# A change to a kernel

A Trainium2 kernel in Tile for eight cores. Each change is traced through the code before it is run; then its result is given, and at the end why.

## The inputs

From the reference program:

~~~python
kernel_name = 'mk_xattn_ffn_d1_seqx_r4_dd884b'
~~~

The reference program's inputs, by name, type and shape, before any split over the cores:

~~~text
x: bfloat16 [16, 100, 256]
ctx_1024: bfloat16 [16, 361, 256]
mask_Bx1x1xS2_ff1: bfloat16 [16, 1, 1, 361]
L0_xattn_wq: bfloat16 [256, 256]
L0_xattn_bq: bfloat16 [256]
L0_xattn_wk: bfloat16 [256, 256]
L0_xattn_bk: bfloat16 [256]
L0_xattn_wv: bfloat16 [256, 256]
L0_xattn_bv: bfloat16 [256]
L0_xattn_wo: bfloat16 [256, 256]
L0_xattn_bo: bfloat16 [256]
L0_ffn_norm_g: bfloat16 [256]
L0_ffn_norm_b: bfloat16 [256]
L0_ffn_slot_g: bfloat16 [256]
L0_ffn_slot_b: bfloat16 [256]
L0_ffn_scale: bfloat16 [1]
L0_ffn_slot_embeds: bfloat16 [16, 64, 256]
L0_ffn_Wg: bfloat16 [16, 256, 512]
L0_ffn_bg: bfloat16 [16, 512]
L0_ffn_Wu: bfloat16 [16, 256, 512]
L0_ffn_bu: bfloat16 [16, 512]
L0_ffn_Wd: bfloat16 [16, 512, 256]
L0_ffn_bd: bfloat16 [16, 256]
~~~

## The kernel

This version passes the check below. Lines that stand in the diff are not repeated here, as marked.

~~~python
from concourse import mybir, bass
from concourse.masks import make_identity
from concourse.libnrt import (
    PhysicalAddress,
    get_dma_mask_from_physical,
    logical_to_physical_core_id,
)
BF = mybir.dt.bfloat16
F32 = mybir.dt.float32
I32 = mybir.dt.int32
ACT = mybir.ActivationFunctionType
ALU = mybir.AluOpType
AX = mybir.AxisListType
ENG = mybir.EngineType
CORES = ("core_a", "core_b", "hbm")
def input_shard_spec():
    return {
# ... lines 18 to 29 stand in the diff
    x, ctx, mask = ins["x"], ins["ctx_1024"], ins["mask_Bx1x1xS2_ff1"]
# ... lines 31 to 112 stand in the diff
        xn2 = cp.tile([N, B, D], BF, name="xn2")
        xhT = cp.tile([128, B, 2, N], BF, name="xhT")
        Ebn = cp.tile([N, E, B, SL], BF, name="Ebn")
        rs_ = cp.tile([N, B, 2], F32, name="rs_")
# ... lines 117 to 129 stand in the diff
            nc.vector.tensor_scalar(out=vv[:P, :n], in0=mv[:P, :n, 1], scalar1=eps_a, scalar2=eps_b, op0=ALU.mult, op1=ALU.add)
            nc.gpsimd.tensor_tensor(out=rs[:P, :n], in0=vv[:P, :n], in1=nhalf[:P, :n], op=ALU.pow)
# ... lines 132 to 141 stand in the diff
            def logits(self, m):
                b, hf = self.b, self.hf
# ... lines 144 to 151 stand in the diff
                nc.tensor.matmul(self.lt, ident[:], self.nmx[:].rearrange("p (t o) -> p t o", o=1).broadcast_to([128, 4, N]),
                                 start=False, stop=True, skip_group_check=True)
                self.DT = rp.tile([128, 4, N], BF, name="DT", bufs=4)
                nc.scalar.activation(out=self.DT[:], in_=self.lt, func=ACT.Exp)
            def norm(self):
                cs = rp.tile([128, 4], F32, name="cs")
                cr = rp.tile([128, 4], F32, name="cr")
                nc.vector.tensor_reduce(out=cs[:], in_=self.DT[:], axis=AX.X, op=ALU.add)
                nc.vector.reciprocal(cr[:], cs[:])
                nc.vector.tensor_tensor(out=self.DT[:], in0=self.DT[:], in1=cr[:].rearrange("p (t o) -> p t o", o=1).broadcast_to([128, 4, N]), op=ALU.mult)
            def flip(self, m, eng):
                for t in range(4):
                    nc.tensor.transpose(m[:N, t * 128:(t + 1) * 128], self.DT[:, t, :], ident[:])
                self.Dn = rp.tile([N, 512], BF, name="Dn", bufs=4)
                eng(self.Dn[:], m[:N, 0:512])
            def slots(self, m, k, eng):
                b, hf = self.b, self.hf
                nc.tensor.matmul(m[:], xn2[:, b, k * 128:(k + 1) * 128], self.Dn[:], start=True, stop=True)
                dst = sT[:, k, hf * 8:hf * 8 + 8, b * SL:(b + 1) * SL]
                src = m[:].rearrange("p (e s) -> p e s", e=8)
                if eng is nc.scalar:
# ... lines 173 to 276 stand in the diff
                        nc.vector.tensor_tensor(out=dg[:], in0=ident[:N, 0:N].rearrange("p (o q) -> p o q", o=1).broadcast_to([N, 8, N]),
                                                in1=nm[:, gg * 8:gg * 8 + 8].rearrange("p (h o) -> p h o", o=1).broadcast_to([N, 8, N]), op=ALU.mult)
                        for t, (k0, kn) in enumerate(KT):
                            s = s_tile()
                            for r in range(2):
                                nc.tensor.matmul(s[:kn, r, 0:4 * N], KTt[64 * r:64 * r + 64, b, gg, k0:k0 + kn],
                                                 qbd[64 * r:64 * r + 64, gg, b, :, :], start=True, stop=False)
# ... lines 284 to 297 stand in the diff
                nc.vector.tensor_tensor(out=on[:, b, :].rearrange("p (h c) -> p h c", h=H), in0=ov[:, :, 0:HD],
                                        in1=rz[:].rearrange("p (h o) -> p h o", o=1).broadcast_to([N, H, HD]), op=ALU.mult)
            def wo(b):
                m = m_tile(BF)
                mo = m[:].rearrange("p (k c) -> p k c", k=2)
                for k in range(2):
                    nc.tensor.transpose(mo[:, k, 0:N], on[:, b, k * 128:(k + 1) * 128], ident[:N, :N])
                vcopy(ot[:, b, :, :], mo[:, :, 0:N])
                m = m_tile()
                for k in range(2):
                    nc.tensor.matmul(m[:N, 0:D], ot[:, b, k, :], w_sb["wo"][:, k, :], start=k == 0, stop=False)
                nc.tensor.matmul(m[:N, 0:D], ones_row[:, 0:N], rows[:, 3, :], start=False, stop=True)
                nc.vector.tensor_tensor(out=x1[:, b, :], in0=m[:N, 0:D], in1=x_sb[:, b, :], op=ALU.add)
            def ln2(b):
                mv, rs = ln_stats(x1[:, b:b + 1, :], 1, 1.0 + EPS, EPS * EPS, f"x1{b}")
                ln_apply(nc.vector, xn2[:, b, :], x1[:, b, :], mv, rs, 0, N)
                m = m_tile(BF)
# ... lines 315 to 404 stand in the diff
                pu = m_tile()
                for c in range(4):
                    for k in range(2):
                        nc.tensor.matmul(pg[:, c * 128:(c + 1) * 128], wg_sb[e][:, k, c * 128:(c + 1) * 128], sT[:, k, e, :], start=k == 0, stop=k == 1)
                for c in range(4):
                    for k in range(2):
                        nc.tensor.matmul(pu[:, c * 128:(c + 1) * 128], wu_sb[e][:, k, c * 128:(c + 1) * 128], sT[:, k, e, :], start=k == 0, stop=k == 1)
                ga[e] = rp.tile([128, 4, 128], BF, name="ga", bufs=3)
                hT[e] = rp.tile([128, 4, 128], BF, name="hT", bufs=3)
                for c in range(4):
                    nc.scalar.activation(out=ga[e][:, c, :], in_=pg[:, c * 128:(c + 1) * 128], func=ACT.Gelu, bias=bcol[:, e * 4 + c:e * 4 + c + 1])
                for c in range(4):
                    nc.vector.scalar_tensor_tensor(out=hT[e][:, c, :], in0=pu[:, c * 128:(c + 1) * 128], scalar=bcol[:, 64 + e * 4 + c:64 + e * 4 + c + 1],
                                                   in1=ga[e][:, c, :], op0=ALU.add, op1=ALU.mult)
            def down(e):
                po = m_tile()
                for c in range(4):
                    nc.tensor.matmul(po[:, 0:D], hT[e][:, c, :], wd_sb[e][:, c, :], start=c == 0, stop=c == 3)
                eo[e] = rp.tile([128, D], BF, name="eo", bufs=4)
                nc.vector.tensor_tensor(out=eo[e][:], in0=po[:, 0:D], in1=bd_bc[:, e, :], op=ALU.add)
# ... lines 425 to 453 stand in the diff
            nc.vector.reciprocal(ry[:], ry[:])
            for b in range(B):
                nc.vector.scalar_tensor_tensor(out=mine[:, b, :], in0=y[:N, b, 0:D], scalar=ry[:, b:b + 1], in1=x1[:, b, :], op0=ALU.mult, op1=ALU.add)
        ov = out[:, :, :].rearrange("(r b) n d -> n r b d", b=B)
        with tc.collective(replica_groups=[list(range(8))], shared_outs=[every[:]], sems=1) as cc:
            (recv,) = cc.sems
            for arm in tc.SwitchCoreId([ENG.Pool], n=256):
                rank = arm.logical % 8
                base = arm.logical - rank
                phys = [logical_to_physical_core_id(base + r, arm.node_id_4) for r in range(8)]
                masks = [get_dma_mask_from_physical(p, phys[0]) for p in phys]
                if rank:
                    pa = PhysicalAddress.from_phys(phys[0])
                    cc.remote_dma(every[:, rank, :], mine[:].rearrange("p b d -> p (b d)"), remote_sem=recv,
                                  pid=pa.pnc, routing_id=pa.rid, dma_engine_mask=masks[rank])
                else:
                    cc.wait_entry_barrier(synchronizes=[every[:]])
                    cc.wait_inc(recv, sum(bin(m).count("1") for m in masks[1:]), acquire=[every[:]])
        nc.sync.dma_start(out=ov[:, 0, :, :], in_=mine[:])
        nc.sync.dma_start(out=ov[:, 1:8, :, :], in_=every[:, 1:8, :].rearrange("p r (b d) -> p r b d", b=B))
~~~

## The check

Each version is built for the chip and then run in the instruction-level simulator with its race detector on. The run must end, and the outputs must be finite and agree with the reference within bounds. A version can fail by a data race, a semaphore race, a deadlock, NaN or inf, wrong values, a read of memory that it has not written, or a refusal by the build. The simulator fills memory that was never written with NaN and refuses most reads of bytes that still belong to an earlier tile. Tile gives a tile its slot at its first write; tiles of one tag take their slots in the order in which the code first writes them, while other ready work may be reordered; a deadlock over slots is found when the kernel is built.

## Change 1, to the kernel above

~~~diff
--- before.py
+++ after.py
@@ -18,12 +18,14 @@
         "x": (CORES, None, None),
         "ctx_1024": (CORES, None, None),
         "mask_Bx1x1xS2_ff1": (CORES, None, None, None),
+        "L0_ffn_slot_embeds": (CORES, None, None),
     }
 B, N, D, S2, H, HD = 2, 100, 256, 361, 16, 16
 E, SL, F = 16, 64, 512
 KT = [(0, 128), (128, 128), (256, 105)]
 EPS = 1e-5
 LIM = 280.0
+NW = 14
 def kernel(tc, ins, outs):
     nc = tc.nc
     out = outs[0]
@@ -31,82 +33,82 @@
     g = lambda n: ins["L0_" + n]
     with tc.sbuf_pool(name="cst", bufs=1) as cp, tc.sbuf_pool(name="rot", bufs=2) as rp:
         ident = cp.tile([128, 128], BF, name="ident")
-        make_identity(nc, ident[:])
+        with tc.high_priority():
+            make_identity(nc, ident[:])
+        ones = cp.tile([128, 128], BF, name="ones")
+        nc.vector.memset(ones[:], 1.0)
+        ones_row = ones[0:1, :]
+        nhalf = cp.tile([128, 2], F32, name="nhalf")
+        nc.vector.memset(nhalf[:], -0.5)
+        warm = cp.tile([1, 2], F32, name="warm")
+        mrow = cp.tile([1, B, 384], BF, name="mrow")
+        nc.vector.memset(mrow[:, :, S2:], 0.0)
         x_sb = cp.tile([N, B, D], BF, name="x_sb")
         ctx_sb = cp.tile([128, B, 3, D], BF, name="ctx_sb")
         w_sb = {nm: cp.tile([128, 2, D], BF, name=nm + "_sb") for nm in ("wk", "wq", "wv", "wo")}
+        se_sb = cp.tile([128, 1, D], BF, name="se_sb")
+        rows = cp.tile([1, 4, D], BF, name="rows")
+        vrow = cp.tile([8, 128], BF, name="vrow")
+        sc_row = cp.tile([1, 1], BF, name="sc_row")
+        brow = cp.tile([128, 128], BF, name="brow")
+        row = lambda nm: g(nm)[:].rearrange("(o d) -> o d", o=1)
         def ld_w(nm):
             nc.sync.dma_start(out=w_sb[nm][:], in_=g("xattn_" + nm)[:, :].rearrange("(k p) d -> p k d", p=128))
         def ld_ctx(b):
             nc.sync.dma_start(out=ctx_sb[:, b, 0:2, :], in_=ctx[b, 0:256, :].rearrange("(t p) d -> p t d", p=128))
-        def ld_ctx_tail(b):
-            nc.scalar.dma_start(out=ctx_sb[0:105, b, 2, :], in_=ctx[b, 256:361, :])
-        rows = cp.tile([1, 4, D], BF, name="rows")
-        mrow = cp.tile([B, S2], BF, name="mrow")
-        mbc = cp.tile([128, B, S2], BF, name="mbc")
-        row = lambda nm: g(nm)[:].rearrange("(o d) -> o d", o=1)
         nc.sync.dma_start(out=x_sb[:], in_=x[:, :, :].rearrange("b n d -> n b d"))
         ld_ctx(0)
-        ld_ctx_tail(0)
+        nc.scalar.dma_start(out=ctx_sb[0:105, 0, 2, :], in_=ctx[0, 256:361, :])
         ld_w("wk")
         nc.scalar.dma_start(out=rows[:, 0, :], in_=row("xattn_bk"))
+        ld_w("wq")
+        nc.scalar.dma_start(out=mrow[:, :, 0:S2], in_=mask[:, :, 0, :].rearrange("b o s -> o b s"))
         nc.scalar.dma_start(out=rows[:, 1, :], in_=row("xattn_bq"))
-        ld_w("wq")
-        nc.scalar.dma_start(out=mrow[:], in_=mask[:, 0, 0, :])
-        nc.scalar.dma_start(out=mbc[:], in_=mask[:, :, 0, :].rearrange("b o s -> o b s").broadcast_to([128, B, S2]))
+        nc.sync.dma_start(out=se_sb[:, 0, :], in_=g("ffn_slot_embeds")[:, :, :].rearrange("e s d -> (e s) d"))
         ld_w("wv")
-        nc.scalar.dma_start(out=rows[:, 2, :], in_=row("xattn_bv"))
         ld_ctx(1)
-        ld_ctx_tail(1)
+        nc.sync.dma_start(out=ctx_sb[0:105, 1, 2, :], in_=ctx[1, 256:361, :])
         ld_w("wo")
-        nc.scalar.dma_start(out=rows[:, 3, :], in_=row("xattn_bo"))
-        vrow = cp.tile([16, 128], BF, name="vrow")
-        for i, nm in enumerate(["ffn_norm_g", "ffn_norm_b", "ffn_slot_g", "ffn_slot_b"]):
+        for i, nm in enumerate(["ffn_slot_g", "ffn_slot_b", "ffn_norm_g", "ffn_norm_b"]):
             nc.gpsimd.dma_start(out=vrow[2 * i:2 * i + 2, :], in_=g(nm)[:].rearrange("(k p) -> k p", p=128))
-        sc_row = cp.tile([1, 1], BF, name="sc_row")
         nc.gpsimd.dma_start(out=sc_row[:], in_=g("ffn_scale")[:].rearrange("(o d) -> o d", o=1))
-        brow = cp.tile([128, 128], BF, name="brow")
+        nc.gpsimd.dma_start(out=rows[:, 2, :], in_=row("xattn_bv"))
+        nc.gpsimd.dma_start(out=rows[:, 3, :], in_=row("xattn_bo"))
         nc.gpsimd.dma_start(out=brow[0:64, :], in_=g("ffn_bg")[:, :].rearrange("e (c p) -> (e c) p", p=128))
         nc.gpsimd.dma_start(out=brow[64:128, :], in_=g("ffn_bu")[:, :].rearrange("e (c p) -> (e c) p", p=128))
-        se_sb = cp.tile([128, 8, D], BF, name="se_sb")
-        nc.sync.dma_start(out=se_sb[:], in_=g("ffn_slot_embeds")[:, :, :].rearrange("e s d -> (e s) d").rearrange("(t p) d -> p t d", p=128))
         bd_bc = cp.tile([128, E, D], BF, name="bd_bc")
         wg_sb, wu_sb, wd_sb = [], [], []
-        for e in range(E):
-            t1 = cp.tile([128, 2, F], BF, tag="wg", bufs=13, name="wg")
-            t2 = cp.tile([128, 2, F], BF, tag="wu", bufs=13, name="wu")
-            t3 = cp.tile([128, 4, D], BF, tag="wd", bufs=13, name="wd")
-            nc.sync.dma_start(out=t1[:], in_=g("ffn_Wg")[e].rearrange("(k p) f -> p k f", p=128))
-            nc.sync.dma_start(out=t2[:], in_=g("ffn_Wu")[e].rearrange("(k p) f -> p k f", p=128))
-            nc.sync.dma_start(out=t3[:], in_=g("ffn_Wd")[e].rearrange("(c p) o -> p c o", p=128))
-            wg_sb.append(t1); wu_sb.append(t2); wd_sb.append(t3)
-            if e in (1, 3, 5, 7):
-                q = 2 * (e - 1)
-                nc.sync.dma_start(out=bd_bc[:, q:q + 4, :], in_=g("ffn_bd")[q:q + 4, :].rearrange("(o e) d -> o e d", o=1).broadcast_to([128, 4, D]))
-        ones = cp.tile([128, 128], BF, name="ones")
-        nc.vector.memset(ones[:], 1.0)
-        ones_row = ones[0:1, :]
-        nhalf = cp.tile([128, 8], F32, name="nhalf")
-        nc.vector.memset(nhalf[:], -0.5)
+        def ld_experts():
+            for e in range(E):
+                t1 = cp.tile([128, 2, F], BF, tag="wg", bufs=NW, name="wg")
+                t2 = cp.tile([128, 2, F], BF, tag="wu", bufs=NW, name="wu")
+                t3 = cp.tile([128, 4, D], BF, tag="wd", bufs=NW, name="wd")
+                if e == 0:
+                    nc.vector.memset(t1[:, 0, 0:1], 0.0)
+                nc.sync.dma_start(out=t1[:], in_=g("ffn_Wg")[e].rearrange("(k p) f -> p k f", p=128))
+                nc.sync.dma_start(out=t2[:], in_=g("ffn_Wu")[e].rearrange("(k p) f -> p k f", p=128))
+                nc.sync.dma_start(out=t3[:], in_=g("ffn_Wd")[e].rearrange("(c p) o -> p c o", p=128))
+                wg_sb.append(t1); wu_sb.append(t2); wd_sb.append(t3)
+                if e in (1, 3, 5, 7):
+                    q = 2 * (e - 1)
+                    nc.sync.dma_start(out=bd_bc[:, q:q + 4, :], in_=g("ffn_bd")[q:q + 4, :].rearrange("(o e) d -> o e d", o=1).broadcast_to([128, 4, D]))
         hsel = cp.tile([128, 8], BF, name="hsel")
         hmask = cp.tile([128, 4], BF, name="hmask")
-        with nc.allow_low_precision("exact 0/1 sums"):
-            nc.vector.tensor_reduce(out=hsel[:], in_=ident[:].rearrange("p (j c) -> p j c", j=8), axis=AX.X, op=ALU.add)
-            nc.vector.tensor_tensor(out=hmask[:], in0=hsel[:, 0:4], in1=hsel[:, 4:8], op=ALU.add)
         xn = cp.tile([N, B, D], BF, name="xn")
         x1 = cp.tile([N, B, D], F32, name="x1")
         xnT = cp.tile([128, 2, B * N], BF, name="xnT")
         vcol = cp.tile([128, 8], F32, name="vcol")
         bcol = cp.tile([128, 128], F32, name="bcol")
-        mb = cp.tile([128, 3, B], F32, name="mb")
+        mb = cp.tile([128, B, 3], F32, name="mb")
         mbs = cp.tile([128, B, 3], F32, name="mbs")
-        maxm = cp.tile([128, B], F32, name="maxm")
+        maxm = cp.tile([1, B], F32, name="maxm")
         ctxT = cp.tile([128, B, 2, S2], BF, name="ctxT")
         KTt = cp.tile([128, B, 2, S2], BF, name="KTt")
         qbd = cp.tile([128, 2, B, 4, N], BF, name="qbd")
         vaug = cp.tile([128, B, 3, H, HD + 1], BF, name="vaug")
         nc.gpsimd.memset(vaug[:, :, :, :, HD:HD + 1], 1.0)
-        seT = cp.tile([128, 2, E * SL], BF, name="seT")
+        se1 = cp.tile([128, 2, 128], BF, name="se1")
+        seT = cp.tile([128, 8, 2, 128], BF, name="seT")
         PT = [cp.tile([128, 3, H * N], BF, name=f"pt{b}") for b in range(B)]
         on = cp.tile([N, B, D], BF, name="on")
         ot = cp.tile([128, B, 2, N], BF, name="ot")
@@ -117,13 +119,13 @@
         ET = cp.tile([128, E, N], BF, name="ET")
         sT = cp.tile([128, 2, E, 128], BF, name="sT")
         every = cp.tile([N, 8, B * D], BF, name="every")
-        nc.gpsimd.memset(every[:], 0.0)
+        nc.gpsimd.memset(every[0:1, 0:1, 0:1], 0.0)
         def ln_stats(src, n, eps_a, eps_b, tag):
             P = src.shape[0]
-            st = rp.tile([128, 8, 6], F32, name="st_" + tag)
-            mv = rp.tile([128, 8, 2], F32, name="mv_" + tag)
-            vv = rp.tile([128, 8], F32, name="vv_" + tag)
-            rs = rp.tile([128, 8], F32, name="rs_" + tag)
+            st = rp.tile([128, 2, 6], F32, name="st_" + tag, bufs=1)
+            mv = rp.tile([128, 2, 2], F32, name="mv_" + tag, bufs=1)
+            vv = rp.tile([128, 2], F32, name="vv_" + tag, bufs=1)
+            rs = rp.tile([128, 2], F32, name="rs_" + tag, bufs=1)
             for i in range(n):
                 nc.vector.bn_stats(out=st[:P, i, :], in_=src[:, i, :])
                 nc.vector.bn_aggr(out=mv[:P, i, :], in_=st[:P, i, :])
@@ -132,10 +134,10 @@
             return mv, rs
         def ln_apply(eng, dst, src, mv, rs, i, P):
             eng.tensor_scalar(out=dst, in0=src, scalar1=mv[:P, i, 0:1], scalar2=rs[:P, i:i + 1], op0=ALU.subtract, op1=ALU.mult)
-        ng = lambda k: vcol[:, 0 + k:1 + k]
-        nb = lambda k: vcol[:, 2 + k:3 + k]
-        sg = lambda k: vcol[:, 4 + k:5 + k]
-        sb_ = lambda k: vcol[:, 6 + k:7 + k]
+        sg = lambda k: vcol[:, 0 + k:1 + k]
+        sb_ = lambda k: vcol[:, 2 + k:3 + k]
+        ng = lambda k: vcol[:, 4 + k:5 + k]
+        nb = lambda k: vcol[:, 6 + k:7 + k]
         class Gate:
             def __init__(self, b, hf):
                 self.b, self.hf = b, hf
@@ -144,8 +146,7 @@
                 self.lt = lt = m[:, 0:4 * N].rearrange("p (t n) -> p t n", t=4)
                 for t in range(4):
                     for k in range(2):
-                        c = (hf * 4 + t) * 128
-                        nc.tensor.matmul(lt[:, t, :], seT[:, k, c:c + 128], xhT[:, b, k, :], start=t == 0 and k == 0, stop=True, skip_group_check=True)
+                        nc.tensor.matmul(lt[:, t, :], seT[:, hf * 4 + t, k, :], xhT[:, b, k, :], start=t == 0 and k == 0, stop=True, skip_group_check=True)
                 self.nmx = rp.tile([128, 4], BF, name="nmx")
                 nc.vector.tensor_reduce(out=self.nmx[:], in_=lt, axis=AX.X, op=ALU.max, negate=True)
             def shift(self):
@@ -173,104 +174,107 @@
                     nc.scalar.activation(out=dst, in_=src, func=ACT.Identity, bias=nb(k), scale=ng(k))
                 else:
                     nc.vector.tensor_scalar(out=dst, in0=src, scalar1=ng(k), scalar2=nb(k), op0=ALU.mult, op1=ALU.add)
-        def combine_exp(b, m_tile):
-            rm = rp.tile([N, 2], F32, name="rm")
-            ms = []
-            for hf in range(2):
-                m = m_tile()
-                for k in range(2):
-                    nc.tensor.matmul(m[:N, :], xhT[:, b, k, :], seT[:, k, hf * 512:(hf + 1) * 512], start=k == 0, stop=k == 1)
-                nc.vector.tensor_reduce(out=rm[:, hf:hf + 1], in_=m[:N, :], axis=AX.X, op=ALU.max)
-                ms.append(m)
-            rmm = rp.tile([N, 1], F32, name="rmm")
-            nc.vector.tensor_reduce(out=rmm[:], in_=rm[:], axis=AX.X, op=ALU.max, negate=True)
-            for hf in range(2):
-                nc.scalar.activation(out=Ebn[:, hf * 8:hf * 8 + 8, b, :], in_=ms[hf][:N, :].rearrange("p (e s) -> p e s", e=8), func=ACT.Exp,
-                                     bias=rmm[:], accum_out=rs_[:, b, hf:hf + 1])
+        class Combine:
+            def __init__(self, b):
+                self.b = b
+                self.rm = rp.tile([N, 2], F32, name="rm")
+                self.rmm = rp.tile([N, 1], F32, name="rmm")
+                self.ms = [None, None]
+            def logits(self, hf, m):
+                self.ms[hf] = m
+                for k in range(2):
+                    nc.tensor.matmul(m[:N, :], xhT[:, self.b, k, :], seT[:, hf * 4:hf * 4 + 4, k, :], start=k == 0, stop=k == 1)
+            def top(self, hf):
+                nc.vector.tensor_reduce(out=self.rm[:, hf:hf + 1], in_=self.ms[hf][:N, :], axis=AX.X, op=ALU.max)
+                if hf == 1:
+                    nc.vector.tensor_reduce(out=self.rmm[:], in_=self.rm[:], axis=AX.X, op=ALU.max, negate=True)
+            def exp(self, hf):
+                nc.scalar.activation(out=Ebn[:, hf * 8:hf * 8 + 8, self.b, :], in_=self.ms[hf][:N, :].rearrange("p (e s) -> p e s", e=8), func=ACT.Exp,
+                                     bias=self.rmm[:], accum_out=rs_[:, self.b, hf:hf + 1])
         vcopy = lambda o, i: nc.vector.tensor_copy(o, i)
         acopy = lambda o, i: nc.scalar.copy(o, i)
+        ctx_ms = tc.manual_schedule(engines={ENG.PE, ENG.Activation, ENG.DVE})
+        ctx_ms.__enter__()
         with tc.psum_pool(name="psA", bufs=1) as pp:
             def m_tile(dt=F32):
                 return pp.tile([128, 512] if dt == F32 else [128, 1024], dt, tag="m", bufs=4, name="m")
             def s_tile():
                 return pp.tile([128, 2, 512], F32, tag="s", bufs=2, name="s")
-            def ctx_transpose(b):
+            def ctx_transpose(b, cpy):
                 m = m_tile(BF)
                 mvw = m[:].rearrange("p (k c) -> p k c", k=2)
                 for k in range(2):
                     for t, (k0, kn) in enumerate(KT):
                         nc.tensor.transpose(mvw[:, k, k0:k0 + kn], ctx_sb[:kn, b, t, k * 128:(k + 1) * 128], ident[:kn, :kn])
-                acopy(ctxT[:, b, 0, :], mvw[:, 0, 0:S2])
-                vcopy(ctxT[:, b, 1, :], mvw[:, 1, 0:S2])
-            def k_proj(b):
+                    cpy[k](ctxT[:, b, k, :], mvw[:, k, 0:S2])
+            qmx = cp.tile([128, 2, B], F32, name="qmx")
+            kmx = cp.tile([128, 2, B], F32, name="kmx")
+            flag = [cp.tile([1, 1], I32, name=f"flag{b}") for b in range(B)]
+            def k_mm(b):
+                ms = [m_tile(), m_tile()]
+                for k in range(2):
+                    for gg in range(2):
+                        nc.tensor.matmul(ms[gg][:, 0:S2], w_sb["wk"][:, k, gg * 128:(gg + 1) * 128], ctxT[:, b, k, :], start=k == 0, stop=False)
                 for gg in range(2):
-                    m = m_tile()
-                    for k in range(2):
-                        nc.tensor.matmul(m[:, 0:S2], w_sb["wk"][:, k, gg * 128:(gg + 1) * 128], ctxT[:, b, k, :], start=k == 0, stop=False)
-                    nc.tensor.matmul(m[:, 0:S2], rows[:, 0, gg * 128:(gg + 1) * 128], ones_row[:, 0:1].broadcast_to([1, S2]), start=False, stop=True)
-                    (acopy if gg == 0 else vcopy)(KTt[:, b, gg, :], m[:, 0:S2])
-            qmx = cp.tile([128, 2, B], F32, name="qmx")
-            def q_proj():
-                for gg in range(2):
-                    m = m_tile()
-                    for k in range(2):
-                        nc.tensor.matmul(m[:, 0:B * N], w_sb["wq"][:, k, gg * 128:(gg + 1) * 128], xnT[:, k, :], start=k == 0, stop=False)
-                    nc.tensor.matmul(m[:, 0:B * N], rows[:, 1, gg * 128:(gg + 1) * 128], ones_row[:, 0:1].broadcast_to([1, B * N]), start=False, stop=True)
-                    mq = m[:, 0:B * N].rearrange("p (b q) -> p b q", b=B)
-                    nc.vector.tensor_reduce(out=qmx[:, gg, :], in_=mq, axis=AX.X, op=ALU.max, apply_absolute_value=True)
-                    for b in range(B):
-                        nc.vector.tensor_tensor(
-                            out=qbd[:, gg, b, :, :],
-                            in0=m[:, b * N:(b + 1) * N].rearrange("p (o q) -> p o q", o=1).broadcast_to([128, 4, N]),
-                            in1=hmask[:].rearrange("p (j o) -> p j o", o=1).broadcast_to([128, 4, N]), op=ALU.mult)
-            flag = [None] * B
+                    nc.tensor.matmul(ms[gg][:, 0:S2], rows[:, 0, gg * 128:(gg + 1) * 128], ones_row[:, 0:1].broadcast_to([1, S2]), start=False, stop=True)
+                return ms
+            def k_out(b, ms, gg, cpy):
+                nc.vector.tensor_reduce(out=kmx[:, gg, b:b + 1], in_=ms[gg][:, 0:S2], axis=AX.X, op=ALU.max, apply_absolute_value=True)
+                cpy(KTt[:, b, gg, :], ms[gg][:, 0:S2])
+            def q_mm(gg):
+                m = m_tile()
+                for k in range(2):
+                    nc.tensor.matmul(m[:, 0:B * N], w_sb["wq"][:, k, gg * 128:(gg + 1) * 128], xnT[:, k, :], start=k == 0, stop=False)
+                nc.tensor.matmul(m[:, 0:B * N], rows[:, 1, gg * 128:(gg + 1) * 128], ones_row[:, 0:1].broadcast_to([1, B * N]), start=False, stop=True)
+                return m
+            def q_max(m, gg):
+                nc.vector.tensor_reduce(out=qmx[:, gg, :], in_=m[:, 0:B * N].rearrange("p (b q) -> p b q", b=B), axis=AX.X, op=ALU.max, apply_absolute_value=True)
+            def q_out(m, gg, b):
+                nc.vector.tensor_tensor(
+                    out=qbd[:, gg, b, :, :],
+                    in0=m[:, b * N:(b + 1) * N].rearrange("p (o q) -> p o q", o=1).broadcast_to([128, 4, N]),
+                    in1=hmask[:].rearrange("p (j o) -> p j o", o=1).broadcast_to([128, 4, N]), op=ALU.mult)
             def guard(b):
-                kmx = rp.tile([128, 2], F32, name="kmx")
-                nc.vector.tensor_reduce(out=kmx[:], in_=KTt[:, b, :, :], axis=AX.X, op=ALU.max, apply_absolute_value=True)
                 pr = rp.tile([128, 2, 8], BF, name="pr")
                 for gg in range(2):
-                    nc.vector.tensor_scalar(out=pr[:, gg, :], in0=hsel[:], scalar1=kmx[:, gg:gg + 1], scalar2=qmx[:, gg, b:b + 1], op0=ALU.mult, op1=ALU.mult)
+                    nc.vector.tensor_scalar(out=pr[:, gg, :], in0=hsel[:], scalar1=kmx[:, gg, b:b + 1], scalar2=qmx[:, gg, b:b + 1], op0=ALU.mult, op1=ALU.mult)
                 m = m_tile()
                 nc.tensor.matmul(m[:, 0:16], ones[:], pr[:].rearrange("p g h -> p (g h)"), start=True, stop=True)
                 bd = rp.tile([128, 1], F32, name="bd")
                 nc.vector.tensor_reduce(out=bd[:], in_=m[:, 0:16], axis=AX.X, op=ALU.max)
                 fl = rp.tile([128, 1], F32, name="fl")
-                nc.vector.tensor_scalar(out=fl[:], in0=bd[:], scalar1=LIM, scalar2=None, op0=ALU.is_gt)
-                nc.vector.scalar_tensor_tensor(out=mbs[:, b, :], in0=fl[:].broadcast_to([128, 3]), scalar=-1e30, in1=mb[:, :, b], op0=ALU.mult, op1=ALU.add)
-                flag[b] = cp.tile([1, 1], I32, name=f"flag{b}")
-                nc.vector.tensor_copy(flag[b][:], fl[0:1, :])
-            def v_proj(b):
-                for t, (k0, kn) in enumerate(KT):
-                    m = m_tile()
-                    for k in range(2):
-                        nc.tensor.matmul(m[:kn, 0:D], ctxT[:, b, k, k0:k0 + kn], w_sb["wv"][:, k, :], start=k == 0, stop=False)
-                    nc.tensor.matmul(m[:kn, 0:D], ones_row[:, 0:kn], rows[:, 2, :], start=False, stop=True)
-                    vcopy(vaug[:kn, b, t, :, 0:HD], m[:kn, 0:D].rearrange("p (h c) -> p h c", h=H))
-            def scores(b):
-                pt = PT[b]
-                for gg in range(2):
-                    for t, (k0, kn) in enumerate(KT):
-                        s = s_tile()
-                        for r in range(2):
-                            nc.tensor.matmul(s[:kn, r, 0:4 * N], KTt[64 * r:64 * r + 64, b, gg, k0:k0 + kn],
-                                             qbd[64 * r:64 * r + 64, gg, b, :, :], start=True, stop=True)
-                        nc.scalar.activation(
-                            out=pt[:kn, t, gg * 8 * N:(gg + 1) * 8 * N].rearrange("p (r c) -> p r c", r=2),
-                            in_=s[:kn, :, 0:4 * N], func=ACT.Exp, bias=mbs[:kn, b, t:t + 1], scale=0.25)
+                nc.vector.tensor_scalar(out=fl[:], in0=bd[:], scalar1=LIM, scalar2=-1e30, op0=ALU.is_gt, op1=ALU.mult)
+                nc.vector.tensor_scalar(out=mbs[:, b, :], in0=mb[:, b, :], scalar1=fl[:], scalar2=None, op0=ALU.add)
+                nc.vector.tensor_scalar(out=flag[b][:], in0=bd[0:1, :], scalar1=LIM, scalar2=None, op0=ALU.is_gt)
+            def v_proj(b, t):
+                k0, kn = KT[t]
+                m = m_tile()
+                for k in range(2):
+                    nc.tensor.matmul(m[:kn, 0:D], ctxT[:, b, k, k0:k0 + kn], w_sb["wv"][:, k, :], start=k == 0, stop=False)
+                nc.tensor.matmul(m[:kn, 0:D], ones_row[:, 0:kn], rows[:, 2, :], start=False, stop=True)
+                vcopy(vaug[:kn, b, t, :, 0:HD], m[:kn, 0:D].rearrange("p (h c) -> p h c", h=H))
+            def score(b, i):
+                gg, t = i // 3, i % 3
+                k0, kn = KT[t]
+                s = s_tile()
+                for r in range(2):
+                    nc.tensor.matmul(s[:kn, r, 0:4 * N], KTt[64 * r:64 * r + 64, b, gg, k0:k0 + kn],
+                                     qbd[64 * r:64 * r + 64, gg, b, :, :], start=True, stop=True)
+                nc.scalar.activation(
+                    out=PT[b][:kn, t, gg * 8 * N:(gg + 1) * 8 * N].rearrange("p (r c) -> p r c", r=2),
+                    in_=s[:kn, :, 0:4 * N], func=ACT.Exp, bias=mbs[:kn, b, t:t + 1], scale=0.25)
             def fallback(b):
                 pt = PT[b]
                 fv = nc.values_load(flag[b][0:1, 0:1], engines=[ENG.PE, ENG.Activation, ENG.DVE], skip_runtime_bounds_check_because="only compared with zero")
                 with tc.If(fv != 0):
-                    nm = rp.tile([N, H], BF, name="nm")
-                    mfb = rp.tile([1, S2], BF, name="mfb", bufs=1)
-                    nc.vector.tensor_scalar(out=mfb[:], in0=mbc[0:1, b, :], scalar1=maxm[0:1, b:b + 1], scalar2=4e9, op0=ALU.subtract, op1=ALU.mult)
+                    nm = rp.tile([N, H], BF, name="nm", bufs=1)
                     for h2 in range(H // 2):
                         s = s_tile()
                         for i in range(2):
                             h = 2 * h2 + i
                             gg, r, j = h // 8, (h // 4) % 2, h % 4
                             nc.tensor.matmul(s[:N, i, 0:S2], qbd[64 * r:64 * r + 64, gg, b, j, :], KTt[64 * r:64 * r + 64, b, gg, :], start=True, stop=False)
-                            nc.tensor.matmul(s[:N, i, 0:S2], ones_row[:, 0:N], mfb[:], start=False, stop=True)
+                            nc.tensor.matmul(s[:N, i, 0:S2], ones_row[:, 0:N], mrow[:, b, 0:S2], start=False, stop=True)
                         nc.vector.tensor_reduce(out=nm[:, 2 * h2:2 * h2 + 2], in_=s[:N, :, 0:S2], axis=AX.X, op=ALU.max, negate=True)
                     for gg in range(2):
                         dg = rp.tile([N, 8, N], BF, name="dg", bufs=1)
@@ -284,14 +288,14 @@
                                 nc.tensor.matmul(s[:kn, r, 0:4 * N], ones[:N, 0:kn], dg[:, 4 * r:4 * r + 4, :], start=False, stop=True)
                             nc.scalar.activation(
                                 out=pt[:kn, t, gg * 8 * N:(gg + 1) * 8 * N].rearrange("p (r c) -> p r c", r=2),
-                                in_=s[:kn, :, 0:4 * N], func=ACT.Exp, bias=mb[:kn, t, b:b + 1], scale=0.25)
-            def av(b):
-                o = m_tile()
+                                in_=s[:kn, :, 0:4 * N], func=ACT.Exp, bias=mb[:kn, b, t:t + 1], scale=0.25)
+            def av(b, o, hs):
                 pt = PT[b]
-                for h in range(H):
+                for h in hs:
                     w = N if h % 8 == 7 else 128
                     for t, (k0, kn) in enumerate(KT):
                         nc.tensor.matmul(o[:w, h * 17:(h + 1) * 17], pt[:kn, t, h * N:h * N + w], vaug[:kn, b, t, h, :], start=t == 0, stop=t == 2)
+            def av_out(b, o):
                 ov = o[:N, 0:H * 17].rearrange("p (h c) -> p h c", h=H)
                 rz = rp.tile([N, H], F32, name="rz")
                 nc.vector.reciprocal(rz[:], ov[:, :, 16])
@@ -315,90 +319,130 @@
                 mx = m[:].rearrange("p (k c) -> p k c", k=2)
                 for k in range(2):
                     nc.tensor.transpose(mx[:, k, 0:N], xn2[:, b, k * 128:(k + 1) * 128], ident[:N, :N])
-                nc.scalar.activation(out=xhT[:, b, 0, :], in_=mx[:, 0, 0:N], func=ACT.Identity, bias=nb(0), scale=ng(0))
-                nc.vector.tensor_scalar(out=xhT[:, b, 1, :], in0=mx[:, 1, 0:N], scalar1=ng(1), scalar2=nb(1), op0=ALU.mult, op1=ALU.add)
+                for k in range(2):
+                    nc.vector.tensor_scalar(out=xhT[:, b, k, :], in0=mx[:, k, 0:N], scalar1=ng(k), scalar2=nb(k), op0=ALU.mult, op1=ALU.add)
+            nc.scalar.activation(out=warm[:], in_=nhalf[0:1, 0:2], func=ACT.Exp)
+            with nc.allow_low_precision("exact 0/1 sums"):
+                nc.vector.tensor_reduce(out=hsel[:], in_=ident[:].rearrange("p (j c) -> p j c", j=8), axis=AX.X, op=ALU.add)
+                nc.vector.tensor_tensor(out=hmask[:], in0=hsel[:, 0:4], in1=hsel[:, 4:8], op=ALU.add)
             mv, rs = ln_stats(x_sb, B, 1.0, EPS, "x")
+            ctx_transpose(0, [acopy, acopy])
+            nc.vector.tensor_reduce(out=maxm[:], in_=mrow[:, :, 0:S2], axis=AX.X, op=ALU.max)
             for b in range(B):
                 ln_apply(nc.vector, xn[:, b, :], x_sb[:, b, :], mv, rs, b, N)
-            ctx_transpose(0)
-            k_proj(0)
             m = m_tile(BF)
             mq = m[:].rearrange("p (k c) -> p k c", k=2)
             for b in range(B):
                 for k in range(2):
                     nc.tensor.transpose(mq[:, k, b * N:(b + 1) * N], xn[:, b, k * 128:(k + 1) * 128], ident[:N, :N])
             vcopy(xnT[:], mq[:, :, 0:B * N])
-            nc.vector.tensor_reduce(out=maxm[:], in_=mbc[:], axis=AX.X, op=ALU.max)
-            m = m_tile(BF)
-            mm_ = m[:, 0:6].rearrange("p (t b) -> p t b", t=3)
-            for t, (k0, kn) in enumerate(KT):
-                nc.tensor.transpose(mm_[:kn, t, :], mrow[0:B, k0:k0 + kn], ident[:B, :B])
-                for b in range(B):
-                    nc.vector.tensor_scalar(out=mb[:kn, t, b:b + 1], in0=mm_[:kn, t, b:b + 1], scalar1=maxm[:kn, b:b + 1], scalar2=1e9, op0=ALU.subtract, op1=ALU.mult)
-            nc.gpsimd.memset(mb[96:128, 2, :], 0.0)
-            q_proj()
+            ks0 = k_mm(0)
+            for b in range(B):
+                nc.vector.tensor_scalar(out=mrow[:, b, 0:S2], in0=mrow[:, b, 0:S2], scalar1=maxm[:, b:b + 1], scalar2=4e9, op0=ALU.subtract, op1=ALU.mult)
+            for gg in range(2):
+                k_out(0, ks0, gg, acopy)
+            qs = [q_mm(0)]
+            q_max(qs[0], 0)
+            q_out(qs[0], 0, 0)
+            qs.append(q_mm(1))
+            q_max(qs[1], 1)
+            m = m_tile()
+            for b in range(B):
+                for t in range(3):
+                    nc.tensor.matmul(m[:, b * 3 + t:b * 3 + t + 1], mrow[:, b, t * 128:(t + 1) * 128], ones_row[:, 0:1], start=True, stop=True)
+            nc.vector.tensor_scalar(out=mb[:].rearrange("p b t -> p (b t)"), in0=m[:, 0:6], scalar1=0.25, scalar2=None, op0=ALU.mult)
             guard(0)
-            scores(0)
-            v_proj(0)
-            ctx_transpose(1)
-            k_proj(1)
-            guard(1)
-            fallback(0)
-            av(0)
-            scores(1)
-            v_proj(1)
-            wo(0)
+            score(0, 0)
+            score(0, 1)
+            q_out(qs[1], 1, 0)
+            mv, rs = ln_stats(se_sb, 1, 1.0, EPS, "se")
             m = m_tile(BF)
             nc.tensor.transpose(m[:, 0:8], vrow[0:8, :], ident[:8, :8])
             vcopy(vcol[:], m[:, 0:8])
-            scl = rp.tile([128, 1], F32, name="scl")
             m = m_tile()
             nc.tensor.matmul(m[:, 0:1], ones_row, sc_row[:], start=True, stop=True)
+            scl = rp.tile([128, 1], F32, name="scl", bufs=1)
             vcopy(scl[:], m[:, 0:1])
-            nc.vector.tensor_scalar(out=vcol[:, 4:8], in0=vcol[:, 4:8], scalar1=scl[:], scalar2=None, op0=ALU.mult)
+            nc.vector.tensor_scalar(out=vcol[:, 0:4], in0=vcol[:, 0:4], scalar1=scl[:], scalar2=None, op0=ALU.mult)
+            sen = rp.tile([128, D], BF, name="sen", bufs=1)
+            ln_apply(nc.vector, sen[:], se_sb[:, 0, :], mv, rs, 0, 128)
+            m = m_tile(BF)
+            for k in range(2):
+                nc.tensor.transpose(m[:, k * 128:(k + 1) * 128], sen[:, k * 128:(k + 1) * 128], ident[:])
+            for k in range(2):
+                nc.vector.tensor_scalar(out=se1[:, k, :], in0=m[:, k * 128:(k + 1) * 128], scalar1=sg(k), scalar2=sb_(k), op0=ALU.mult, op1=ALU.add)
+            with tc.collective(replica_groups=[list(range(8))], shared_outs=[seT[:]], sems=1) as cc:
+                (recv,) = cc.sems
+                cc.remote_dma_broadcast_einops(seT[:].rearrange("p r k c -> p r (k c)"), se1[:].rearrange("p k c -> p (k c)"), remote_sem=recv, repeat="R p f -> S p R f")
+                cc.wait_inc(recv, 16, acquire=[seT[:]])
+            score(0, 2)
+            ld_experts()
+            v_proj(0, 0)
+            score(0, 3)
+            v_proj(0, 1)
+            score(0, 4)
+            v_proj(0, 2)
+            score(0, 5)
+            ctx_transpose(1, [vcopy, vcopy])
+            for gg in range(2):
+                q_out(qs[gg], gg, 1)
+            ks1 = k_mm(1)
+            for gg in range(2):
+                k_out(1, ks1, gg, vcopy)
+            guard(1)
+            fallback(0)
+            score(1, 0)
+            score(1, 1)
+            o = m_tile()
+            av(0, o, range(0, 8))
+            score(1, 2)
+            av(0, o, range(8, 16))
+            av_out(0, o)
+            score(1, 3)
+            v_proj(1, 0)
+            wo(0)
+            score(1, 4)
+            v_proj(1, 1)
+            v_proj(1, 2)
             m = m_tile(BF)
             nc.tensor.transpose(m[:, 0:128], brow[:], ident[:])
             vcopy(bcol[:], m[:, 0:128])
-            sen = cp.tile([128, 8, D], BF, name="sen")
-            mv, rs = ln_stats(se_sb, 8, 1.0, EPS, "se")
-            for t in range(8):
-                ln_apply(nc.gpsimd, sen[:, t, :], se_sb[:, t, :], mv, rs, t, 128)
-            for half in range(2):
-                m = m_tile(BF)
-                ms = m[:].rearrange("p (k c) -> p k c", k=2)
-                for t in range(4):
-                    for k in range(2):
-                        nc.tensor.transpose(ms[:, k, t * 128:(t + 1) * 128], sen[:, half * 4 + t, k * 128:(k + 1) * 128], ident[:])
-                for k in range(2):
-                    nc.vector.tensor_scalar(out=seT[:, k, half * 512:(half + 1) * 512], in0=ms[:, k, :], scalar1=sg(k), scalar2=sb_(k), op0=ALU.mult, op1=ALU.add)
+            ln2(0)
+            score(1, 5)
             G = [[Gate(b, hf) for hf in range(2)] for b in range(B)]
-            ln2(0)
-            for hf in range(2):
-                G[0][hf].logits(m_tile())
-                G[0][hf].shift()
-                G[0][hf].norm()
-                G[0][hf].flip(m_tile(BF), vcopy)
-                for k in range(2):
-                    G[0][hf].slots(m_tile(), k, nc.vector)
+            C = [Combine(b) for b in range(B)]
             fallback(1)
-            av(1)
+            G[0][0].logits(m_tile())
+            o = m_tile()
+            av(1, o, range(0, 16))
+            av_out(1, o)
+            G[0][0].shift()
+            G[0][1].logits(m_tile())
             wo(1)
-            combine_exp(0, m_tile)
+            G[0][1].shift()
+            G[0][0].norm()
             ln2(1)
         with tc.psum_pool(name="psB", bufs=1, reuse_waits="tile") as pp:
             def m_tile(dt=F32):
                 return pp.tile([128, 512] if dt == F32 else [128, 1024], dt, tag="m", bufs=6, name="m2")
             y = pp.tile([128, 2, 512], F32, tag="y", bufs=1, name="y")
+            G[0][0].flip(m_tile(BF), acopy)
             G[1][0].logits(m_tile())
             G[1][0].shift()
+            G[0][0].slots(m_tile(), 0, nc.scalar)
+            G[0][0].slots(m_tile(), 1, nc.scalar)
             G[1][0].norm()
             G[1][1].logits(m_tile())
             G[1][1].shift()
             G[1][0].flip(m_tile(BF), acopy)
             G[1][0].slots(m_tile(), 0, nc.scalar)
             G[1][0].slots(m_tile(), 1, nc.vector)
-            combine_exp(1, m_tile)
-            G[1][1].norm()
+            for b in range(B):
+                for hf in range(2):
+                    C[b].logits(hf, m_tile())
+                    C[b].top(hf)
+                for hf in range(2):
+                    C[b].exp(hf)
             ga, hT, eo = {}, {}, {}
             def gate_up(e):
                 pg = m_tile()
@@ -425,29 +469,40 @@
             def combine(e):
                 for b in range(B):
                     nc.tensor.matmul(y[:N, b, 0:D], ET[64 * b:64 * b + 64, e, :], eo[e][64 * b:64 * b + 64, :], start=e == 0, stop=e == E - 1)
-            with tc.manual_schedule(engines={ENG.PE}):
-                for i in range(E + 1):
-                    if i < E:
-                        gate_up(i)
-                    if i == 1:
-                        G[1][1].flip(m_tile(BF), vcopy)
-                    if i == 2:
-                        for hf in range(2):
-                            m = m_tile(BF)
-                            for j in range(8):
-                                e = hf * 8 + j
-                                nc.tensor.transpose(m[:, j * N:(j + 1) * N], Ebn[:, e, :, :].rearrange("p b s -> p (b s)"), ident[:N, :N])
-                            (acopy if hf else vcopy)(ET[:, hf * 8:hf * 8 + 8, :], m[:, 0:8 * N].rearrange("p (e n) -> p e n", e=8))
-                    if i >= 1:
-                        down(i - 1)
-                    if i == 3:
-                        G[1][1].slots(m_tile(), 0, nc.vector)
-                        G[1][1].slots(m_tile(), 1, nc.scalar)
-                    if i >= 3 and i % 2 == 1:
-                        combine(i - 3)
-                        combine(i - 2)
-                combine(E - 2)
-                combine(E - 1)
+            def et_flip(hf):
+                m = m_tile(BF)
+                for j in range(8):
+                    nc.tensor.transpose(m[:, j * N:(j + 1) * N], Ebn[:, hf * 8 + j, :, :].rearrange("p b s -> p (b s)"), ident[:N, :N])
+                (vcopy if hf else acopy)(ET[:, hf * 8:hf * 8 + 8, :], m[:, 0:8 * N].rearrange("p (e n) -> p e n", e=8))
+            for i in range(E + 1):
+                if i < E:
+                    gate_up(i)
+                if i == 2:
+                    et_flip(0)
+                if i >= 1:
+                    down(i - 1)
+                if i == 1:
+                    G[0][1].norm()
+                if i == 2:
+                    G[0][1].flip(m_tile(BF), vcopy)
+                if i == 3:
+                    G[0][1].slots(m_tile(), 0, nc.vector)
+                    G[0][1].slots(m_tile(), 1, nc.scalar)
+                if i == 4:
+                    G[1][1].norm()
+                if i == 5:
+                    G[1][1].flip(m_tile(BF), acopy)
+                if i == 6:
+                    G[1][1].slots(m_tile(), 0, nc.vector)
+                    G[1][1].slots(m_tile(), 1, nc.scalar)
+                if i == 8:
+                    et_flip(1)
+                if i >= 3 and i % 2 == 1:
+                    combine(i - 3)
+                    combine(i - 2)
+            combine(E - 2)
+            combine(E - 1)
+            ctx_ms.__exit__(None, None, None)
             mine = cp.tile([N, B, D], BF, name="mine")
             ry = cp.tile([N, B], F32, name="ry")
             nc.vector.tensor_reduce(out=ry[:], in_=rs_[:], axis=AX.X, op=ALU.add)
~~~

### Trace

1. The hunks, in order.
- Input spec: `"L0_ffn_slot_embeds": (CORES, None, None)`, and NW = 14.
- Loads: `mrow` becomes [1,2,384]; `mbc` goes; `se_sb` becomes [128,1,256]; `vrow` becomes [8,128] in a new row order; several loads change queue. `ld_experts` is deferred, with 14 buffers for wg, wu and wd.
- Tiles: `mb` [128,B,3], `maxm` [1,B], `se1`, `seT` [128,8,2,128]; `every` is set in one element only; the stats tiles shrink to n = 2 with bufs=1.
- `vcol` indices swap. Gate logits index `seT` by tile. `Combine` becomes a class.
- psA helpers are split; `qmx`, `kmx` and `flag` are allocated early; `manual_schedule` covers PE, Activation and DVE.
- A broadcast collective fills `seT` with one semaphore. The fallback uses `mrow` instead of `mfb`.
- psB: Gate, `et_flip` and `combine` calls move.

2. Shards. E*SL = 1024 rows over eight cores leaves 2 experts, so 2*64 = 128 rows. `"e s d -> (e s) d"` gives [128,256], which fits `se_sb[:, 0, :]`. `ln_stats(se_sb, 1, ...)` touches i = 0 only, and the x call has n = 2. `nhalf` [128,2] covers both.

3. Vector rows. `vrow` holds slot_g in 0:2, slot_b in 2:4, norm_g in 4:6 and norm_b in 6:8. `sg`, `sb_`, `ng` and `nb` read 0, 2, 4 and 6. The scale acts on `vcol[:, 0:4]`, which is slot g and b. They agree.

4. Mask. Are columns 361..383 of `mrow` written before `mrow[:, b, t*128:(t+1)*128]` at t = 2 reads 256..383? The memset of `mrow[:, :, S2:]` writes them and the DMA writes 0..360. The in-place scaling gives (mask - max)*4e9, which matches the removed `mfb`. The K=1 matmuls put it in column b*3+t, and the factor 0.25 gives the old 1e9. Each matmul has `start=True`; the Trainium skill's PSUM page says this clears bits, not data, and no column here is accumulated twice. All six columns have 128 rows, so `mb` is full and the old memset of rows 96:128 is not missed. `maxm` on partition 0 is enough for its only readers, on partition 0.

5. Guard. `fl` is now 0 or -1e30 and `mbs = mb + fl`, the same value as before. `flag[b]` is the comparison written as int32. `kmx` for both gg comes from `k_out`, and `qmx` from both `q_max` calls, all before `guard(0)`; `kmx` for b = 1 comes before `guard(1)`. `score(0,0)` and `score(0,1)` need gg = 0 only; `q_out(qs[1], 1, 0)` precedes `score(0, 3)`.

6. PSUM slots in psA: 4 m banks plus 2*2 for s make 8. Can the long-lived `qs` tiles lock the pool? Both live until `q_out(qs[gg], gg, 1)`, after `ctx_transpose(1)`. In between come the mb tile, guard, vrow, scale, sen, three v_proj and one ctx tile, each consumed before the next needs more than the two remaining slots. A free-pool allocator, as Tile has, hands those two out in turn. Then k_mm(1) takes two with `qs` already released. Later `o` and a gate tile are live together with at most one more. No cycle.

7. psB: 6 m plus 2 y banks. Combine holds two tiles until `exp`; gate_up holds two and down one. `nmx` has two buffers and each shift precedes the second next logits. DT and Dn each make four tiles in four buffers. eo: at i = 5, tile 4 needs the slot of tile 0, freed by combine(0) at i = 3. ga and hT have at most two live of three.

8. Expert order. gate_up(0) needs hf = 0 of both batches: G[0][0].slots and G[1][0].slots precede the loop. gate_up(8) needs hf = 1: slots come at i = 3 and i = 6. ET 0:8 is written at i = 2 and read from i = 3; ET 8:16 at i = 8 and first read at i = 11. i = 9 reads experts 6 and 7. The last trips read 14 and 15 after down(15) at i = 16.

9. `seT` layout. `se1` is [p, k, c]; the receiver puts it at [p, R, k, c], so slot R*128 + c. Gate tile `hf * 4 + t` equals that R, and `Combine` streams four R blocks of 128 as 512 columns. Both match the old column order. A 2-D output with a multi-dimensional rhs already occurs in the score matmul.

10. Semaphore of the broadcast: `wait_inc(recv, 16, acquire=[seT[:]])`. Eight senders would contribute two increments each if one sender's 16 engines are split among eight destinations; the helper's body is not printed, so this rests on an unseen line. PE reads of `seT` are ordered by the acquire. Pool blocks there, but the se pow it depends on precedes it, and the x1 pow depends on later work. No cycle appears. The final collective has its own semaphore.

11. Expert loads. The memset of `t1` at e = 0 is overwritten by the DMA, a tracked write after write. Trips 14 and 15 wait for gate_up(0), (1) and down(0), (1), none of which needs a later sync DMA; `bd_bc` is done by e = 7.

12. Space: experts grow by 6144 bytes, while se_sb and sen lose 3584 each and mbc, mfb and the stats tiles shrink. The net is negative.

13. `every`. Only element [0,0,0] is now set. On rank 0 blocks 1..7 are filled by seven senders before the acquire, and block 0 is never read. On ranks 1..7 the last DMA, `in_=every[:, 1:8, :]`, which goes into that core's own `out`, reads bytes that no core wrote. Does that fail? In the old code these cores wrote zeros there, wrong for the reference, and that version passes; so the compared output is rank 0's. The DMA feeds no arithmetic. Whether the check also scans those outputs for finiteness is not shown. This stays the main open risk.

14. Smaller points. `warm` reads `nhalf`, which is set. `av` with w = 128 reads at most column 728 for h = 6, inside the written 800. The psB pool takes psA banks under its reuse waits. K reductions and copies on one bank by DVE and ACT are serialised by bank tracking.

15. Weighing: nothing certain was found on core 0's path. The riskiest new access is the gathered `seT`, closed by `wait_inc(recv, 16, acquire=[seT[:]])`. The unset `every` on ranks 1..7 is a possible NaN, but those outputs cannot be compared, given that zeros passed. The forecast is a pass, with that reservation.

Verdict before the run: it passes the check (chance of passing: 64 in 100).

### Result

The version read memory that it had not written, or went out of bounds.

~~~text
concourse.bass_interp.WorkerFailure: Worker process crashed during simulation: 3 (exit code 1), 6 (exit code 1)
Worker 3 raised RuntimeError: Attempt to read data for sbuf tensor every_173 (id: 49) accessed memory that's uninitialized
(The other workers' errors are in this exception's `raised`, and on stderr.)
~~~

## Trying a fix

Step 13 already found this fault. The tensor `every_173` is the tile `every`, and workers 3 and 6 are ranks 2 and 5, which receive nothing into blocks 1 to 7. A repair can write those blocks before the last DMA; `nc.gpsimd.memset(every[:], 0.0)` does so on every rank.

~~~diff
--- before.py
+++ after.py
@@ -120,5 +120,5 @@
         sT = cp.tile([128, 2, E, 128], BF, name="sT")
         every = cp.tile([N, 8, B * D], BF, name="every")
-        nc.gpsimd.memset(every[0:1, 0:1, 0:1], 0.0)
+        nc.gpsimd.memset(every[:], 0.0)
         def ln_stats(src, n, eps_a, eps_b, tag):
             P = src.shape[0]
~~~

The full memset covers all 100 partitions and 8 blocks, so ranks 1 to 7 store zeros as in the version that passed. Rank 0 still orders its last DMA behind the arrivals with `acquire=[every[:]]`. The tile keeps its size, so space is unchanged. The crash came at one of the last reads, so the compute before it probably ran; what remains is a hidden race around the new `seT` broadcast, or wrong values that the crash kept from being compared. Chance of passing: 80 in 100.

The patched version passed the check.

The run confirms that filling all of `every` ends the refused read and that no further fault fails this check; the patched version was not run on a chip. The patch cures the fault: the last DMA, which reads blocks 1 to 7, now follows the memset that writes them. It gives up one part of the change, the one-element memset on Pool. A fill later in the code, before the final collective, is another place to mend.

## Why change 1 failed

The rule that decides the case comes from the check's own text: a read of memory that the version has not written fails it, and the source of a DMA is such a read, whether or not anyone compares what it stores. Before the change, the memset over the whole of `every` protected the last DMA on the ranks that take the `if rank:` arm.

On a chip those ranks would store leftover SBUF bytes where zeros stood; the printed code does not settle whether anyone uses those outputs, so harm there is unclear, and not run.

The trace in hindsight. Step 13 found the access and waved it through: "The DMA feeds no arithmetic. Whether the check also scans those outputs for finiteness is not shown." It asked whether the unwritten bytes would be compared, though the check lists "a read of memory that it has not written" as a failure of its own. "Zeros passed" showed only that defined bytes passed.

Step 10 is also wrong: "Pool blocks there". By default `cc.wait_inc` holds no engine; this core's later accesses to `seT` wait. Its count of 16 is right, two from each of eight senders, since this is a push with `repeat=`.

Step 14 checks only h = 6, whose read ends at column 728, inside the written 800; h = 14 ends at 1528, inside the written 1600, so its conclusion holds.

Step 15 names the gathered `seT` as the riskiest new access; the read of `every` that step 13 had left open was the one that failed, and the patched version passed with the `seT` collective unchanged.

To carry over. When a whole-buffer memset is narrowed in a kernel whose cores take different arms, list for each rank who writes every block before the common read at the end; a DMA out of an unwritten block fails this check even if nobody compares the result.
